# A change to a kernel

A Trainium2 kernel in Tile for eight cores. Each change is traced through the code before it is run; then its result is given, and at the end why.

## The reference

~~~python
import numpy as np
import jax
import jax.numpy as jnp
def _softmax(x, axis=-1):
    return jax.nn.softmax(x, axis=axis)
def _gelu(x):
    return jax.nn.gelu(x, approximate=True)
def _silu(x):
    return jax.nn.silu(x)
def _sigmoid(x):
    return jax.nn.sigmoid(x)
def _layernorm(x, axis=-1, eps=1e-05):
    m = jnp.mean(x, axis=axis, keepdims=True)
    v = jnp.var(x, axis=axis, keepdims=True)
    return (x - m) / jnp.sqrt(v + eps)
def _scatter_add(tgt, idx, src, axis=0):
    return tgt.at[idx].add(src)
def _segment_sum(src, seg, n):
    return jax.ops.segment_sum(src, seg, n)
kernel_name = 'mk_adj_resnorm_d2_adj_r2_97d3ad'
def setup_float32(seed: int=0):
    np.random.seed(seed)
    _w = jnp.asarray
    def _rec_inputs():
        import jax
        import jax.numpy as jnp
        _gk = jax.random.key(0)
        x = -0.001003 + 1 * jax.random.normal(jax.random.fold_in(_gk, 1), (4096, 128), jnp.float32)
        _a = jax.random.bernoulli(jax.random.fold_in(_gk, 2), 0.000976562, (4096, 4096))
        _a = jnp.logical_or(_a, jnp.swapaxes(_a, -1, -2))
        _a = jnp.logical_or(_a, jnp.eye(4096, dtype=bool))
        _af = _a.astype(jnp.float32)
        _af = _af * jax.random.uniform(jax.random.fold_in(_gk, 3), (4096, 4096), jnp.float32, 0.05, 0.999999)
        adj = _af
        return (x, adj)
    x, adj = _rec_inputs()
    def _L0_gnn_setup():
        import jax, jax.numpy as jnp
        import numpy as np
        N = 3072
        HID = 128
        T = 350
        DENSITY = 0.05
        key = jax.random.key(0)
        k1, k2, k3, k4, k5, k6 = jax.random.split(key, 6)
        h = jax.random.normal(k1, (N, HID), dtype=jnp.float32)
        a = jax.random.uniform(k2, (N, N), dtype=jnp.float32)
        mask = jax.random.uniform(k3, (N, N)) < DENSITY
        adj = jnp.where(mask, a, 0.0)
        simlar = jax.random.normal(k4, (N, N), dtype=jnp.float32)
        s = 1.0 / np.sqrt(HID)
        W_proj = jax.random.uniform(k5, (HID, HID), minval=-s, maxval=s, dtype=jnp.float32)
        b_proj = jnp.zeros((HID,), dtype=jnp.float32)
        W_gcn = jax.random.uniform(k6, (HID, HID), minval=-s, maxval=s, dtype=jnp.float32)
        b_gcn = jnp.zeros((HID,), dtype=jnp.float32)
        return {'h': h, 'adj': adj, 'simlar': simlar, 'W_proj': W_proj, 'b_proj': b_proj, 'W_gcn': W_gcn, 'b_gcn': b_gcn}
    _L0_gnn_all = _L0_gnn_setup()
    _L0_gnn_in = {k: v for k, v in _L0_gnn_all.items() if k in ('W_proj', 'b_proj', 'W_gcn', 'b_gcn')}
    del _L0_gnn_all
    def _L1_gnn_setup():
        import jax, jax.numpy as jnp
        import numpy as np
        N = 4096
        IN_F = 128
        OUT_F = 128
        key = jax.random.key(0)
        ks = jax.random.split(key, 7)
        feats = jax.random.normal(ks[0], (N, IN_F), dtype=jnp.float32)
        node_adj = jax.random.normal(ks[1], (N, N), dtype=jnp.float32)
        edge_adj = jax.random.normal(ks[2], (N, N), dtype=jnp.float32)
        node_weight = jax.random.normal(ks[3], (2 * IN_F, OUT_F), dtype=jnp.float32) * 0.05
        node_bias = jax.random.normal(ks[4], (OUT_F,), dtype=jnp.float32) * 0.05
        edge_weight = jax.random.normal(ks[5], (IN_F, OUT_F), dtype=jnp.float32) * 0.05
        edge_bias = jax.random.normal(ks[6], (OUT_F,), dtype=jnp.float32) * 0.05
        return {'feats': feats, 'node_adj': node_adj, 'edge_adj': edge_adj, 'node_weight': node_weight, 'node_bias': node_bias, 'edge_weight': edge_weight, 'edge_bias': edge_bias}
    _L1_gnn_all = _L1_gnn_setup()
    _L1_gnn_in = {k: v for k, v in _L1_gnn_all.items() if k in ('node_weight', 'node_bias', 'edge_weight', 'edge_bias')}
    del _L1_gnn_all
    return {'x': x, 'adj': adj, 'L0_gnn_W_proj': _L0_gnn_in['W_proj'], 'L0_gnn_b_proj': _L0_gnn_in['b_proj'], 'L0_gnn_W_gcn': _L0_gnn_in['W_gcn'], 'L0_gnn_b_gcn': _L0_gnn_in['b_gcn'], 'L1_gnn_node_weight': _L1_gnn_in['node_weight'], 'L1_gnn_node_bias': _L1_gnn_in['node_bias'], 'L1_gnn_edge_weight': _L1_gnn_in['edge_weight'], 'L1_gnn_edge_bias': _L1_gnn_in['edge_bias']}
def reference_float32(x, adj, L0_gnn_W_proj, L0_gnn_b_proj, L0_gnn_W_gcn, L0_gnn_b_gcn, L1_gnn_node_weight, L1_gnn_node_bias, L1_gnn_edge_weight, L1_gnn_edge_bias):
    import jax
    import jax.numpy as jnp
    def _L0_gnn_ref(h, adj, simlar, W_proj, b_proj, W_gcn, b_gcn):
        import jax, jax.numpy as jnp
        import numpy as np
        N = 3072
        HID = 128
        T = 350
        DENSITY = 0.05
        sim = jnp.tanh(adj * simlar)
        filt = sim * (adj > 0).astype(sim.dtype)
        vals, idx = jax.lax.top_k(filt, T)
        nnz = jnp.sum(filt != 0, axis=1)
        keep = jnp.arange(T)[None, :] < nnz[:, None]
        rows = jnp.arange(filt.shape[0])[:, None]
        new_adj = jnp.zeros_like(filt).at[rows, idx].set(jnp.where(keep, vals, 0.0))
        h2 = jnp.tanh(h @ W_proj + b_proj)
        feat = jax.nn.relu(new_adj @ (h2 @ W_gcn) + b_gcn)
        return feat
    def _L1_gnn_ref(feats, node_adj, edge_adj, node_weight, node_bias, edge_weight, edge_bias):
        import jax, jax.numpy as jnp
        import numpy as np
        N = 4096
        IN_F = 128
        OUT_F = 128
        pos = jnp.matmul((node_adj > 0).astype(feats.dtype), feats)
        neg = jnp.matmul((node_adj < 0).astype(feats.dtype), feats)
        node_support = jnp.concatenate([pos, neg], axis=1)
        node_output = jnp.matmul(node_support, node_weight)
        node_output = node_output + node_bias * jnp.diagonal(edge_adj)[:, None]
        edge_support = jnp.matmul(edge_adj, feats)
        edge_output = jnp.matmul(edge_support, edge_weight)
        edge_output = edge_output + edge_bias * jnp.diagonal(node_adj)[:, None]
        return node_output + edge_output
    x = _layernorm(x + _L0_gnn_ref(x, adj, adj, L0_gnn_W_proj, L0_gnn_b_proj, L0_gnn_W_gcn, L0_gnn_b_gcn), axis=-1)
    x = _layernorm(x + _L1_gnn_ref(x, adj, adj, L1_gnn_node_weight, L1_gnn_node_bias, L1_gnn_edge_weight, L1_gnn_edge_bias), axis=-1)
    return x
_drawn_inputs = setup_float32
def setup_float32(seed=0):
    import zlib
    import numpy as np
    out = dict(_drawn_inputs(seed))
    spreads = {'L0_gnn_b_proj': (0.0, 0.1), 'L0_gnn_b_gcn': (0.0, 0.1)}
    factors = {'L1_gnn_node_bias': 4.151, 'L1_gnn_edge_bias': 3.981}
    for name, (base, spread) in spreads.items():
        noise = np.random.default_rng([zlib.crc32(name.encode()), seed]).standard_normal(out[name].shape)
        drawn = base * np.exp(spread * noise) if base else spread * noise
        out[name] = jnp.asarray(drawn.astype(out[name].dtype))
    for name, factor in factors.items():
        out[name] = (out[name] * factor).astype(out[name].dtype)
    return out
def setup_inputs():
    return {k: jnp.asarray(v).astype(jnp.bfloat16) for k, v in setup_float32(0).items()}
def reference(**inputs):
    out = reference_float32(**{k: v.astype(jnp.float32) for k, v in inputs.items()})
    return jax.tree.map(lambda v: v.astype(jnp.bfloat16), out)
~~~

## The kernel

This version passes the check below. Lines that stand in the diff are not repeated here, as marked.

~~~python
import concourse.bass as bass
from concourse import mybir
from concourse.masks import make_identity
BF = mybir.dt.bfloat16
F32 = mybir.dt.float32
ALU = mybir.AluOpType
ACTF = mybir.ActivationFunctionType
ENG = mybir.EngineType
GROUPS = [list(range(8))]
EPS = 1e-5
TOP = 350
LIMIT = 350.0
def input_shard_spec():
    return {
        "adj": (("core_a", "core_b", "hbm"), None),
        "x": (("core_a", "core_b", "hbm"), None),
    }
def kernel(tc, ins, outs):
    nc = tc.nc
    adj, x, out = ins["adj"], ins["x"], outs[0]
    with (
        tc.sbuf_pool(name="big", bufs=1) as big,
        tc.sbuf_pool(name="const", bufs=1) as const,
        tc.sbuf_pool(name="work", bufs=2) as work,
        tc.psum_pool(name="pw", bufs=2) as pw,
    ):
        row = lambda v: v.rearrange("(a o) -> a o", a=1)
        at = [big.tile([128, 32, 256], BF, name=f"at{h}") for h in range(2)]
        pmt = [big.tile([128, 32 * 256 + 16 * h], BF, name=f"pm{h}") for h in range(2)]
        pm = [t[:, 0:8192].rearrange("p (k i) -> p k i", i=256) for t in pmt]
        nm = [big.tile([128, 32, 256], BF, name=f"nm{h}") for h in range(2)]
        nats = {0: big.tile([128, 4096], BF, name="nat0"), 1: big.tile([128, 4096], BF, name="nat1")}
        xT = const.tile([128, 512], BF, name="xT")
        h2T = const.tile([128, 512], BF, name="h2T")
        Gm = const.tile([128, 4, 128], BF, name="Gm")
        G = big.tile([128, 8, 4, 128], BF, name="G")
        S = [big.tile([128, 32, 128], BF, name=f"S{q}") for q in range(2)] * 2
        wp = const.tile([128, 128], BF, name="wp")
        wg = const.tile([128, 128], BF, name="wg")
        bp = const.tile([128, 1], BF, name="bp")
        wr = const.tile([128, 3, 128], BF, name="wr")
        wl = const.tile([128, 3, 128], BF, name="wl")
        wd = const.tile([128, 5, 128], BF, name="wd")
        bg = const.tile([128, 128], BF, name="bg")
        bne = const.tile([128, 128], BF, name="bne")
        bnc = const.tile([128, 128], BF, name="bnc")
# ... lines 47 to 58 stand in the diff
            nc.sync.dma_start_transpose(
                out=at[q // 2][:, lo:hi, (q % 2) * 128:(q % 2 + 1) * 128],
                in_=adj[q * 128:(q + 1) * 128, lo * 128:hi * 128])
        def load_n(q, g):
            nc.sync.dma_start(out=nats[q][:, g * 1024:(g + 1) * 1024], in_=adj[q * 128:(q + 1) * 128, g * 1024:(g + 1) * 1024])
        def ln_a(src):
            st = work.tile([128, 6], F32, name="st")
            mv = work.tile([128, 2], F32, name="mv", bufs=4)
            ve = work.tile([128, 1], F32, name="ve")
            rs = work.tile([128, 1], F32, name="rs", bufs=4)
            nc.vector.bn_stats(st[:], src)
            nc.vector.bn_aggr(mv[:], st[:])
            nc.vector.tensor_scalar(ve[:], mv[:, 1:2], EPS, None, ALU.add)
            nc.gpsimd.tensor_tensor(rs[:], ve[:], mhalf[:, 0:1], ALU.pow)
            return mv, rs
        def u_piece(q, g, eng=nc.vector):
            h, o = q // 2, (q % 2) * 128
            src = at[h][:, g * 8:g * 8 + 8, o:o + 128]
            r = work.tile([128, 8, 128], BF, name="r", bufs=3)
            u = work.tile([128, 8, 128], BF, name="u", bufs=4)
            nc.vector.tensor_scalar(r[:], src, 0.0, None, ALU.max)
            if eng is nc.scalar:
                nc.scalar.activation(u[:], r[:], ACTF.Square)
            else:
                eng.tensor_tensor(u[:], r[:], r[:], ALU.mult)
            return lambda: nc.scalar.activation(S[q][:, g * 8:g * 8 + 8, :], u[:], ACTF.Tanh)
        l0 = {}
        def l0_mm(q, g):
            if g == 0:
                l0[q] = pw.tile([128, 512], F32, name="ps")
                nc.tensor.matmul(l0[q][:, :128], ones[:], bg[:], start=True, stop=False)
            for k in range(g * 8, g * 8 + 8):
                nc.tensor.matmul(l0[q][:, :128], S[q][:, k, :], G[:, k // 4, k % 4, :], start=False, stop=(k == 31))
        def l0_ln_a(q):
            ps = l0[q]
            y = work.tile([128, 128], F32, name="y", bufs=4)
            nc.vector.scalar_tensor_tensor(y[:], ps[:, :128], 0.0, xo[:, q, :], ALU.max, ALU.add)
            mv, rs = ln_a(y[:])
            return q, y, mv, rs
# ... lines 98 to 104 stand in the diff
            if eng is nc.scalar:
                nc.scalar.activation(v(dst[h]), v(at[h]), ACTF.Sign)
            else:
                nc.vector.tensor_scalar(v(dst[h]), v(at[h]), 0.0, None, (ALU.is_gt, ALU.is_lt)[m - 1])
        def exchange(dst, src, pat):
            with tc.collective(replica_groups=GROUPS, shared_outs=[dst], sems=1) as cc:
                n = cc.remote_dma_broadcast_einops(dst, src, remote_sem=cc.sems[0], repeat=pat)
                cc.wait_inc(cc.sems[0], n, acquire=[dst])
        def enter(q):
            cm = tc.collective(replica_groups=GROUPS, shared_outs=[every[q][:]], sems=1)
            return cm, cm.__enter__()
        def leave(q, cm, cc):
            n = cc.remote_dma_broadcast_einops(every[q][:], xp[q][:], remote_sem=cc.sems[0], repeat="R p f -> S p R f")
            cc.wait_inc(cc.sems[0], n, acquire=[every[q][:]])
            cm.__exit__(None, None, None)
        def evac(eng, dst, src):
            if eng is nc.scalar:
                nc.scalar.copy(dst, src)
            else:
                nc.vector.tensor_copy(dst, src)
        with tc.manual_schedule(engines={ENG.PE, ENG.Pool, ENG.DVE, ENG.Activation, ENG.SP}):
            with tc.psum_pool(name="pa", bufs=1, reuse_waits="tile") as pa:
                acc = [[pa.tile([128, 256], F32, name=f"acc{m}0")] for m in range(3)]
                mats = [at, pm, nm]
                def l1_mm(e, m, h, last=3, lo=0, hi=256, rs=range(8)):
                    for r in rs:
                        nc.tensor.matmul(acc[m][h][:, lo:hi], every[e][:, r, :], mats[m][h][:, r * 4 + e, lo:hi],
                                         start=(e == 0 and r == 0 and lo == 0), stop=(e == last and r == 7))
                nc.vector.memset(ones[:], 1.0)
                nc.vector.memset(epst[:], EPS)
                nc.sync.dma_start(out=xo[:], in_=x[:, :].rearrange("(t p) f -> p t f", p=128))
                nc.scalar.dma_start(out=wp[:], in_=ins["L0_gnn_W_proj"][:, :])
                nc.sync.dma_start(out=wg[:], in_=ins["L0_gnn_W_gcn"][:, :])
                make_identity(nc, ident[:])
                nc.gpsimd.dma_start(out=bp[:], in_=ins["L0_gnn_b_proj"].rearrange("(p a) -> p a", a=1))
# ... lines 140 to 154 stand in the diff
                        tp = pe.tile([128, 8, 128], BF, name="tp", bufs=3)
                        for k in range(8):
                            kk = g * 8 + k
                            nc.tensor.transpose(tp[:, k, :], nats[q][:, kk * 128:(kk + 1) * 128], ident[:])
                        tps[q, g] = tp
                    def ev(eng, q, g):
                        o = (q % 2) * 128
                        evac(eng, at[q // 2][:, g * 8:(g + 1) * 8, o:o + 128], tps[q, g][:])
                    V, A = nc.vector, nc.scalar
                    def keep_warm(n):
                        for g in range(n):
                            nc.tensor.matmul(acc[2][0][:, 0:128], ones[:], ones[:], start=True, stop=True)
                    keep_warm(21)
                    tp = pe.tile([128, 8, 128], BF, name="tp", bufs=3)
# ... lines 169 to 174 stand in the diff
                    tr(0, 0)
                    ev(V, 0, 0)
                    ps = pw.tile([128, 512], F32, name="ps")
                    for t in range(4):
                        nc.tensor.matmul(ps[:, t * 128:(t + 1) * 128], h2T[:, t * 128:(t + 1) * 128], wg[:], start=True, stop=True)
                    nc.scalar.copy(Gm[:].rearrange("p a b -> p (a b)"), ps[:])
                    exchange(G[:], Gm[:], "R p t o -> S p R t o")
                    tr(0, 1)
                    ev(A, 0, 1)
                    u_piece(0, 0)()
                    nc.vector.memset(nats[1][:, 1024:1025], 0.0)
                    for g in (1, 2, 3):
                        load_n(1, g)
                    tr(0, 2)
                    tr(0, 3)
                    ev(V, 0, 2)
# ... lines 191 to 207 stand in the diff
                    nw, ew = ins["L1_gnn_node_weight"], ins["L1_gnn_edge_weight"]
                    nc.sync.dma_start(out=wr[:, 0, :], in_=ew[:, :])
                    nc.sync.dma_start(out=wr[:, 1:3, :], in_=nw.rearrange("(s p) o -> p s o", s=2))
# ... lines 211 to 218 stand in the diff
                    l0_mm(0, 2)
                    l0_mm(0, 3)
                    tr(1, 1)
                    ln0 = l0_ln_a(0)
                    ev(V, 1, 1)
                    tr(1, 2)
                    tr(1, 3)
                    fin0 = l0_ln_b(ln0)
                    ev(A, 1, 2)
                    ev(A, 1, 3)
                    exchange(every[0][:], xp[0][:], "R p f -> S p R f")
                    load_t(2, 8, 32)
                    u_piece(1, 1)()
                    l0_mm(1, 0)
                    u_piece(1, 2)()
                    u_piece(1, 3)()
                    fin0()
                    mask(V, 1, 0, 0)
                    mask(V, 2, 0, 0)
                    u_piece(2, 0, nc.scalar)()
                    mask(V, 1, 0, 1)
                    l1_mm(0, 0, 0)
                    l0_mm(1, 1)
                    l0_mm(1, 2)
                    l1_mm(0, 1, 0, rs=range(0, 4))
                    l0_mm(1, 3)
                    ln1 = l0_ln_a(1)
                    l1_mm(0, 1, 0, rs=range(4, 8))
                    q2, q3 = (0, 128), (128, 256)
                    mask(V, 1, 1, 0, *q2)
                    fin1 = l0_ln_b(ln1)
                    exchange(every[1][:], xp[1][:], "R p f -> S p R f")
                    load_t(3)
                    l1_mm(0, 2, 0)
                with tc.psum_pool(name="pb", bufs=1, reuse_waits="tile") as pb:
# ... lines 254 to 277 stand in the diff
                    l0_mm(2, 0)
                    l1_mm(0, 2, 1, 3, *q2)
                    s22 = u_piece(2, 2, nc.gpsimd)
                    u_piece(2, 1)()
                    s22()
                    u_piece(2, 3)()
                    fin1()
                    mask(V, 2, 0, 1)
                    mask(V, 1, 1, 1, *q2)
                    l1_mm(1, 0, 0)
                    l1_mm(1, 1, 0)
                    for g in (1, 2, 3):
                        l0_mm(2, g)
                    l1_mm(1, 2, 0)
# ... lines 292 to 298 stand in the diff
                    mask(A, 2, 1, 0, *q3)
                    for m in range(3):
                        l1_mm(1, m, 1, 3, *q2)
                    fin2 = l0_ln_b(ln2)
                    leave(2, cm, cc)
                    s32 = u_piece(3, 2, nc.gpsimd)
                    u_piece(3, 0)()
                    u_piece(3, 1)()
                    s32()
                    u_piece(3, 3)()
                    mask(V, 1, 1, 0, *q3)
                    mask(V, 1, 1, 1, *q3)
                    fin2()
                    mask(V, 1, 0, 3)
                    mask(V, 2, 0, 3)
                    mask(A, 2, 1, 1, *q3)
                    for e in range(2):
                        l1_mm(e, 0, 1, 3, *q3)
                    l1_mm(0, 2, 1, 3, *q3)
                    l1_mm(2, 0, 0)
                    l1_mm(2, 1, 0)
                    l0_mm(3, 0)
                    l0_mm(3, 1)
                    l0_mm(3, 2)
                    l0_mm(3, 3)
                    cm, cc = enter(3)
                    ln3 = l0_ln_a(3)
                    l1_mm(2, 2, 0)
                    mask(V, 1, 1, 2)
                    fin3 = l0_ln_b(ln3)
                    leave(3, cm, cc)
                    for e in range(2):
                        l1_mm(e, 1, 1, 3, *q3)
                    l1_mm(1, 2, 1, 3, *q3)
                    l1_mm(2, 0, 1)
                    mask(A, 2, 1, 2)
                    mask(A, 2, 1, 3)
                    fin3()
                    mask(V, 1, 1, 3)
                    prep2()
                    allf = [const.tile([128, 8, 2, 128], BF, name=f"allf{h}") for h in range(2)]
                    nc.scalar.activation(warm[:], epst[:], ACTF.Sqrt)
                    xT3 = const.tile([128, 128], BF, name="xT3")
                    ym = const.tile([128, 128], BF, name="ym")
                    ya = const.tile([128, 8, 128], BF, name="ya")
                    flags = const.tile([1, 8, 2], BF, name="flags")
                    cnt = const.tile([1, 4], F32, name="cnt")
# ... lines 346 to 362 stand in the diff
                            if h not in accs:
                                accs[h] = work.tile([128, 3, 256], BF, name="accs")
# ... lines 365 to 375 stand in the diff
                                in_=allf[h][ps].rearrange("p r t f -> p r (t f)"))
# ... lines 377 to 403 stand in the diff
                                for u in range(2):
                                    sem, dst = cc.sems[1 + t * 2 + g * 2 + u], allf[1][lo:lo + n, :, u, :]
                                    inc = cc.remote_dma_broadcast_einops(dst, fin[g * 2 * n + u:(g + 1) * 2 * n:2, :], remote_sem=sem, repeat="R p f -> S p R f")
                                    cc.wait_inc(sem, inc, acquire=[dst])
                            for g in range(pieces):
                                store(queues[g % 2], 1, slice(t * 64 + g * n, t * 64 + g * n + n))
                        ps = pw.tile([128, 1024], BF, name="ps")
                        nc.tensor.transpose(ps[:, 0:128], xp[3][:], ident[:])
                        nc.vector.tensor_copy(xT3[:], ps[:, 0:128])
                        l1_mm(3, 1, 0)
                        l1_mm(3, 0, 0)
                        cp(V, 1, 0)
                        ps = pw.tile([128, 512], F32, name="ps")
                        nc.tensor.matmul(ps[:, 0:128], xT3[:], wd[:, 4, :], start=True, stop=True)
                        nc.vector.tensor_copy(ym[:], ps[:, 0:128])
                        inc = cc.remote_dma_broadcast_einops(ya[:], ym[:], remote_sem=cc.sems[9], repeat="R p f -> S p R f")
                        cc.wait_inc(cc.sems[9], inc, acquire=[ya[:]])
                        l1_mm(3, 2, 0)
                        bias(0, [pw.tile([128, 512], F32, name="ps") for t in range(2)])
                        cp(V, 0, 0)
                        cp(V, 2, 0)
                        count(0)
                        l1_mm(2, 1, 1, rs=range(0, 4))
                        for t in range(2):
                            for m in (1, 0, 2):
                                proj(0, t, m)
                        ln_out(cc, (nc.sync, nc.sync))
                        l1_mm(2, 1, 1, rs=range(4, 8))
                        l1_mm(2, 2, 1)
                        l1_mm(3, 1, 1)
                        cp(A, 1, 1)
                        count(1)
                        nc.vector.tensor_scalar(mine[:], cnt[:, 0:2], LIMIT, None, ALU.is_gt)
                        inc = cc.remote_dma_broadcast_einops(flags[:], mine[:], remote_sem=cc.sems[8], repeat="R p f -> S p R f")
                        cc.wait_inc(cc.sems[8], inc, acquire=[flags[:]])
                        l1_mm(3, 2, 1, 3, 0, 128)
                        cp(A, 2, 1)
                        l1_mm(3, 0, 1, 3, 0, 128)
                        cp(V, 0, 1, 0, 128)
                        cp(V, 0, 1, 128, 256)
                        bias(1, [acc[0][0], acc[1][0]])
                        for t in range(2):
                            for m in (1, 2):
                                proj(1, t, m, False)
                        proj(1, 0, 0, True)
                        tail = acc[2][0][:, 0:128]
                        for r in range(8):
                            nc.tensor.matmul(tail, every[3][:, r, :], mats[0][1][:, r * 4 + 3, 128:256], start=(r == 0), stop=(r == 7))
                        tails = const.tile([128, 128], BF, name="tails")
                        ln_half(cc, 0, (nc.sync, nc.scalar), 1)
                        nc.scalar.copy(tails[:], tail)
                        proj(1, 1, 0, False)
# ... lines 456 to 464 stand in the diff
                        v8 = const.tile([128, 8], F32, name="v8")
                        nc.vector.memset(rem[:, 4096:4098], 2.0)
                        for q in range(4):
                            nc.gpsimd.dma_start(out=nats[0][:], in_=adj[q * 128:(q + 1) * 128, :])
                            nc.vector.tensor_scalar(rem[:, 0:4096], nats[0][:], 0.0, None, ALU.max)
                            nc.vector.tensor_tensor(rem[:, 0:4096], rem[:, 0:4096], nats[0][:], ALU.mult)
                            nc.scalar.activation(filt, rem[:, 0:4096], ACTF.Tanh)
                            nc.vector.tensor_copy(rem[:, 0:4096], filt)
                            nc.vector.memset(rem[:, 4096:4098], 2.0)
                            for i in range((TOP + 2) // 8):
                                nc.vector.max(v8[:], rem[:, 0:4098])
                                nc.vector.match_replace(rem[:, 0:4098], v8[:], rem[:, 0:4098], -1.0)
                            nc.vector.tensor_scalar(rem[:, 0:4096], rem[:, 0:4096], 0.0, None, ALU.max)
                            nc.vector.tensor_tensor(nats[1][:], filt, rem[:, 0:4096], ALU.subtract)
                            for g in range(4):
                                tp = pw.tile([128, 8, 128], BF, name="ps")
                                for k in range(8):
                                    kk = g * 8 + k
                                    nc.tensor.transpose(tp[:, k, :], nats[1][:, kk * 128:(kk + 1) * 128], ident[:])
                                nc.vector.tensor_copy(S[q][:, g * 8:(g + 1) * 8, :], tp[:])
                            for g in range(4):
                                l0_mm(q, g)
                            f = l0_ln_b(l0_ln_a(q))
                            f()
                            exchange(every[q][:], xp[q][:], "R p f -> S p R f")
                        for h in range(2):
                            for e in range(4):
                                mask(V, 1, h, e)
                        for h in range(2):
# ... lines 494 to 507 stand in the diff
                                else:
                                    ln_half(cc2, 0, (nc.gpsimd, nc.gpsimd), 1)
                                    ln_half(cc2, 1, (nc.gpsimd, nc.gpsimd), 2)
~~~

## The check

Each version is built for the chip and then run in the instruction-level simulator with its race detector on. The run must end, and the outputs must be finite and agree with the reference within bounds. A version can fail by a data race, a semaphore race, a deadlock, NaN or inf, wrong values, a read of memory that it has not written, or a refusal by the build. The simulator fills memory that was never written with NaN and refuses most reads of bytes that still belong to an earlier tile. Tile gives a tile its slot at its first write; tiles of one tag take their slots in the order in which the code first writes them, while other ready work may be reordered; a deadlock over slots is found when the kernel is built.

## Change 1, to the kernel above

~~~diff
--- before.py
+++ after.py
@@ -47,12 +47,12 @@
         diag = const.tile([128, 512], BF, name="diag")
         ones = const.tile([128, 128], BF, name="ones")
         ident = const.tile([128, 128], BF, name="ident")
-        sel = const.tile([128, 2, 2, 128], BF, name="sel")
+        db = const.tile([128, 512], BF, name="db")
         xo = const.tile([128, 4, 128], BF, name="xo")
         mhalf = const.tile([128, 4], F32, name="mhalf")
         epst = const.tile([128, 1], F32, name="epst")
         warm = const.tile([128, 1], F32, name="warm")
-        x1 = [const.tile([128, 128], BF, name=f"x1{q}") for q in range(4)]
+        xb = [const.tile([128, 128], BF, name=f"xb{q}") for q in range(4)]
         xp = [const.tile([128, 128], BF, name=f"xp{q}") for q in range(4)]
         every = [const.tile([128, 8, 128], BF, name=f"every{q}") for q in range(4)]
         def load_t(q, lo=0, hi=32):
@@ -98,7 +98,11 @@
         def l0_ln_b(a):
             q, y, mv, rs = a
             nc.vector.tensor_scalar(xp[q][:, 1:128], y[:, 1:128], mv[:, 0:1], rs[:], ALU.subtract, ALU.mult)
-            return lambda: nc.gpsimd.tensor_scalar(x1[q][:], y[:], mv[:, 0:1], rs[:], ALU.subtract, ALU.mult)
+            def fin():
+                x1 = work.tile([128, 128], F32, name="x1")
+                nc.gpsimd.tensor_scalar(x1[:], y[:], mv[:, 0:1], rs[:], ALU.subtract, ALU.mult)
+                nc.gpsimd.tensor_tensor(xb[q][:], x1[:], db[:, q * 128:(q + 1) * 128], ALU.add)
+            return fin
         def mask(eng, m, h, e, lo=0, hi=256):
             dst = (None, pm, nm)[m]
             v = lambda a: a[:].rearrange("p (r e) i -> p e r i", e=4)[:, e, :, lo:hi]
@@ -140,15 +144,24 @@
                 for g in range(4):
                     load_n(0, g)
                 load_n(1, 0)
+                nc.scalar.dma_start(out=bne[0:1, :], in_=row(ins["L1_gnn_node_bias"]))
+                nc.scalar.dma_start(out=bne[1:2, :], in_=row(ins["L1_gnn_edge_bias"]))
                 nc.scalar.activation(warm[:], epst[:], ACTF.Tanh)
                 nc.vector.memset(bg[:], 0.0)
                 nc.vector.memset(mhalf[:], -0.5)
                 for q in range(4):
                     nc.vector.memset(xp[q][:], 1.0)
                 nc.vector.memset(bne[:], 0.0)
-                nc.vector.memset(sel[:], 0.0)
                 nc.vector.memset(diag[:], 0.0)
                 nc.gpsimd.dma_start(out=bg[0:1, :], in_=row(ins["L0_gnn_b_gcn"]))
+                pid = nc.sync.partition_id()
+                flat = adj[:, :].flatten()
+                body = flat[bass.ds(pid * 512, 511 * 4097)].rearrange("(a b) -> a b", b=4097)[:, 0:1].rearrange("a b -> b a")
+                last = flat[bass.ds(pid * 512 + 511 * 4097, 1)].rearrange("(a b) -> a b", b=1)
+                with nc.allow_non_contiguous_dma(reason="diagonal"):
+                    for r in range(2):
+                        nc.sync.dma_start(out=diag[r:r + 1, 0:511], in_=body)
+                        nc.sync.dma_start(out=diag[r:r + 1, 511:512], in_=last)
                 with tc.psum_pool(name="pe", bufs=1, reuse_waits="tile") as pe:
                     tps = {}
                     def tr(q, g):
@@ -169,6 +182,9 @@
                     for t in range(4):
                         nc.tensor.transpose(tp[:, t, :], xo[:, t, :], ident[:])
                     nc.vector.tensor_copy(xT[:], tp[:, 0:4, :].rearrange("p a b -> p (a b)"))
+                    wmb = const.tile([128, 1], F32, name="wmb")
+                    nc.vector.tensor_reduce(wmb[:], bne[:], op=ALU.add, axis=mybir.AxisListType.X)
+                    nc.vector.scalar_tensor_tensor(bnc[:], wmb[:].broadcast_to([128, 128]), -1.0 / 128, bne[:], ALU.mult, ALU.add)
                     ps = pw.tile([128, 512], F32, name="ps")
                     nc.tensor.matmul(ps[:], wp[:], xT[:], start=True, stop=True)
                     nc.scalar.activation(h2T[:], ps[:], ACTF.Tanh, bias=bp[:])
@@ -191,17 +207,12 @@
                     ev(A, 0, 3)
                     u_piece(0, 1)()
                     u_piece(0, 2)()
-                    nc.vector.memset(diag[0:2, 0:1], 0.0)
-                    pid = nc.gpsimd.partition_id()
-                    flat = adj[:, :].flatten()
-                    body = flat[bass.ds(pid * 512, 511 * 4097)].rearrange("(a b) -> a b", b=4097)[:, 0:1].rearrange("a b -> b a")
-                    last = flat[bass.ds(pid * 512 + 511 * 4097, 1)].rearrange("(a b) -> a b", b=1)
-                    with nc.allow_non_contiguous_dma(reason="diagonal"):
-                        for r in range(2):
-                            nc.gpsimd.dma_start(out=diag[r:r + 1, 0:511], in_=body)
-                            nc.gpsimd.dma_start(out=diag[r:r + 1, 511:512], in_=last)
                     tr(1, 0)
                     u_piece(0, 3)()
+                    ps = pw.tile([128, 512], F32, name="ps")
+                    for q in range(4):
+                        nc.tensor.matmul(ps[:, q * 128:(q + 1) * 128], diag[:, q * 128:(q + 1) * 128], bnc[:], start=True, stop=True)
+                    nc.scalar.copy(db[:], ps[:])
                     ev(V, 1, 0)
                     u_piece(1, 0)()
                     load_t(2, 0, 8)
@@ -211,8 +222,6 @@
                     nc.sync.dma_start(out=wl[:, 0, :], in_=ew[0:1, :].partition_broadcast(128))
                     for s in range(2):
                         nc.sync.dma_start(out=wl[:, 1 + s, :], in_=nw[s * 128:s * 128 + 1, :].partition_broadcast(128))
-                    nc.sync.dma_start(out=bne[0:1, :], in_=row(ins["L1_gnn_node_bias"]))
-                    nc.sync.dma_start(out=bne[1:2, :], in_=row(ins["L1_gnn_edge_bias"]))
                     keep_warm(10)
                     l0_mm(0, 0)
                     l0_mm(0, 1)
@@ -254,24 +263,18 @@
                     for m in range(3):
                         acc[m].append(pb.tile([128, 256], F32, name=f"acc{m}1"))
                     wm = const.tile([128, 4], F32, name="wm")
-                    wf = const.tile([128, 4, 128], F32, name="wf")
+                    wf = const.tile([128, 3, 128], F32, name="wf")
                     def center(dst, src, n):
                         nc.vector.tensor_reduce(wm[:, 0:n], src, op=ALU.add, axis=mybir.AxisListType.X)
                         for m in range(n):
                             nc.vector.scalar_tensor_tensor(dst[:, m, :], wm[:, m:m + 1].broadcast_to([128, 128]), -1.0 / 128, src[:, m, :], ALU.mult, ALU.add)
-                    def prep0():
-                        for s in range(2):
-                            for t in range(2):
-                                nc.vector.tensor_copy(sel[:, s, t, s * 64:(s + 1) * 64], ident[:].rearrange("p (c u) -> p u c", u=2)[:, t, :])
                     def prep1():
                         nc.vector.tensor_tensor(wf[:, 0:3, :], wr[:], wl[:], ALU.subtract)
-                        nc.vector.tensor_copy(wf[:, 3, :], bne[:])
                     def prep2():
-                        center(wf, wf, 4)
+                        center(wf, wf, 3)
                         nc.vector.tensor_copy(wd[:, 0:3, :], wf[:, 0:3, :])
                         nc.vector.tensor_tensor(wd[:, 3, :], wf[:, 1, :], wf[:, 2, :], ALU.add)
                         nc.vector.tensor_scalar(wd[:, 4, :], wf[:, 2, :], -1.0, None, ALU.mult)
-                        nc.vector.tensor_copy(bnc[:], wf[:, 3, :])
                     mask(A, 2, 1, 0, *q2)
                     for m in range(2):
                         l1_mm(0, m, 1, 3, *q2)
@@ -292,7 +295,6 @@
                     mask(A, 2, 1, 1, *q2)
                     mask(V, 1, 0, 2)
                     mask(V, 2, 0, 2)
-                    prep0()
                     ln2 = l0_ln_a(2)
                     cm, cc = enter(2)
                     prep1()
@@ -346,17 +348,12 @@
                     mine = const.tile([1, 2], BF, name="mine")
                     flag = const.tile([1, 1], mybir.dt.int32, name="flag")
                     ops, accs = {}, {}
-                    with tc.collective(replica_groups=GROUPS, shared_outs=[a[:] for a in (*allf, flags, ya)], sems=4 + 6) as cc:
+                    with tc.collective(replica_groups=GROUPS, shared_outs=[a[:] for a in (*allf, flags, ya)], sems=6 + 6) as cc:
                         def bias(h, banks):
                             for t in range(2):
-                                ops[h, t] = ps = banks[t][:, 0:128]
-                                if h == 1:
-                                    nc.tensor.matmul(ps, diag[:, 256 + t * 128:384 + t * 128], bnc[:], start=True, stop=False)
-                                    nc.tensor.matmul(ps, ident[:], x1[2 + t][:], start=False, stop=False)
-                                    continue
-                                nc.tensor.matmul(ps, diag[:, 0:256].rearrange("p (c u) -> p u c", u=2)[:, t, :], bnc[:], start=True, stop=False)
-                                for s in range(2):
-                                    nc.tensor.matmul(ps, sel[:, s, t, :], x1[s][:], start=False, stop=False)
+                                ops[h, t] = banks[t][:, 0:128]
+                            if h == 1:
+                                nc.tensor.matmul(ops[1, 1], ident[:], xb[3][:], start=True, stop=False)
                         def count(h):
                             nc.vector.tensor_reduce(cnt[:, h:h + 1], acc[1][h][0:1, :], op=ALU.max, axis=mybir.AxisListType.X)
                         def cp(eng, m, h, lo=0, hi=256):
@@ -365,11 +362,8 @@
                             evac(eng, accs[h][:, m, lo:hi], acc[m][h][:, lo:hi])
                         def proj(h, t, m, stop=None):
                             w = m if h == 0 or m == 0 else m + 2
-                            if h == 0:
-                                a = accs[0][:, m, :].rearrange("p (c u) -> p u c", u=2)[:, t, :]
-                            else:
-                                a = accs[1][:, m, t * 128:(t + 1) * 128]
-                            nc.tensor.matmul(ops[h, t], a, wd[:, w, :], start=False, stop=(m == 2) if stop is None else stop)
+                            a = accs[h][:, m, t * 128:(t + 1) * 128]
+                            nc.tensor.matmul(ops[h, t], a, wd[:, w, :], start=(m == 1 and (h, t) != (1, 1)), stop=(m == 2) if stop is None else stop)
                         def store(eng, h, ps):
                             eng.dma_start(
                                 out=out[:, :].rearrange("(r h p t) f -> h p r (t f)", r=8, h=2, t=2)[h, ps],
@@ -377,27 +371,38 @@
                         def ln_out(cc, queues):
                             fin = work.tile([128, 2, 128], BF, name="fin")
                             sq = work.tile([128, 2, 128], BF, name="sq")
+                            yf = work.tile([128, 2, 128], F32, name="yf")
                             rs = work.tile([128, 2], F32, name="rs2")
                             for t in range(2):
-                                nc.scalar.activation(sq[:, t, :], ops[0, t], ACTF.Square, accum_out=rs[:, t:t + 1])
+                                nc.vector.tensor_tensor(yf[:, t, :], ops[0, t], xb[t][:], ALU.add)
+                                nc.scalar.activation(sq[:, t, :], yf[:, t, :], ACTF.Square, accum_out=rs[:, t:t + 1])
                             nc.scalar.activation(rs[:], rs[:], ACTF.Sqrt, bias=epst[:], scale=1.0 / 128)
                             nc.vector.reciprocal(rs[:], rs[:])
-                            nc.vector.tensor_scalar(fin[:, 0, :], ops[0, 0], rs[:, 0:1], None, ALU.mult)
-                            nc.scalar.activation(fin[:, 1, :], ops[0, 1], ACTF.Copy, scale=rs[:, 1:2])
-                            for g in range(2):
-                                ps, sem = slice(g * 64, g * 64 + 64), cc.sems[7 * g]
-                                inc = cc.remote_dma_broadcast_einops(allf[0][ps], fin[ps], remote_sem=sem, repeat="R p t f -> S p R t f")
-                                cc.wait_inc(sem, inc, acquire=[allf[0][ps]])
+                            nc.vector.tensor_scalar(fin[:, 0, :], yf[:, 0, :], rs[:, 0:1], None, ALU.mult)
+                            nc.scalar.activation(fin[:, 1, :], yf[:, 1, :], ACTF.Copy, scale=rs[:, 1:2])
+                            for c in range(2):
+                                for u in range(2):
+                                    sem, dst = cc.sems[(0, 7, 10, 11)[c * 2 + u]], allf[0][c * 64:c * 64 + 64, :, u, :]
+                                    inc = cc.remote_dma_broadcast_einops(dst, fin[u:128:2, c, :], remote_sem=sem, repeat="R p f -> S p R f")
+                                    cc.wait_inc(sem, inc, acquire=[dst])
                             for g in range(2):
                                 store(queues[g], 0, slice(g * 64, g * 64 + 64))
                         def ln_half(cc, t, queues, pieces):
                             fin = work.tile([128, 128], BF, name="finh")
                             sq = work.tile([128, 128], BF, name="sqh")
                             rs = work.tile([128, 1], F32, name="rsh")
-                            nc.scalar.activation(sq[:], ops[1, t], ACTF.Square, accum_out=rs[:])
+                            src = ops[1, t]
+                            if t == 0:
+                                yf = work.tile([128, 128], F32, name="yh")
+                                nc.vector.tensor_tensor(yf[:], src, xb[2][:], ALU.add)
+                                src = yf[:]
+                            nc.scalar.activation(sq[:], src, ACTF.Square, accum_out=rs[:])
                             nc.scalar.activation(rs[:], rs[:], ACTF.Sqrt, bias=epst[:], scale=1.0 / 128)
                             nc.vector.reciprocal(rs[:], rs[:])
-                            nc.vector.tensor_scalar(fin[:], ops[1, t], rs[:], None, ALU.mult)
+                            if t == 0:
+                                nc.vector.tensor_scalar(fin[:], src, rs[:], None, ALU.mult)
+                            else:
+                                nc.scalar.activation(fin[:], src, ACTF.Copy, scale=rs[:])
                             n = 64 // pieces
                             for g in range(pieces):
                                 lo = t * 64 + g * n
@@ -456,9 +461,9 @@
                         for r in range(8):
                             nc.tensor.matmul(ops[1, 1], mats[2][1][:, r * 4 + 3, 128:256], ya[:, r, :], start=False, stop=False)
                         nc.tensor.matmul(ops[1, 1], tails[:], wd[:, 0, :], start=False, stop=True)
-                        ln_half(cc, 1, (nc.sync, nc.scalar), 2)
                         nc.vector.tensor_reduce(cnt[:, 2:3], flags[:].rearrange("p r f -> p (r f)"), op=ALU.max, axis=mybir.AxisListType.X)
                         nc.vector.tensor_copy(flag[:], cnt[:, 2:3])
+                        ln_half(cc, 1, (nc.sync, nc.scalar), 2)
                     over = nc.values_load(flag[0:1, 0:1], min_val=0, max_val=1)
                     with tc.If(over != 0, preferred_fallthrough_block=False):
                         filt, rem = pmt[0][:].bitcast(F32), pmt[1][:].bitcast(F32)
@@ -494,14 +499,14 @@
                             for m in range(3):
                                 for e in range(4):
                                     l1_mm(e, m, h)
-                        with tc.collective(replica_groups=GROUPS, shared_outs=[a[:] for a in allf], sems=2 + 6) as cc2:
+                        with tc.collective(replica_groups=GROUPS, shared_outs=[a[:] for a in allf], sems=6 + 6) as cc2:
                             for h in range(2):
                                 accs[h] = work.tile([128, 3, 256], BF, name="accs")
                                 for m in range(3):
                                     cp(V, m, h)
                                 bias(h, [pw.tile([128, 512], F32, name="ps") for t in range(2)])
                                 for t in range(2):
-                                    for m in range(3):
+                                    for m in (1, 0, 2):
                                         proj(h, t, m)
                                 if h == 0:
                                     ln_out(cc2, (nc.gpsimd, nc.gpsimd))
~~~

### Trace

1. Hunks in the diff's order.
- Constants: `sel` [128,2,2,128] BF is replaced by `db` [128,512] BF, 1024 bytes each. `x1[q]` becomes `xb[q]`, the same size.
- `l0_ln_b`: the returned function now writes an F32 work tile `x1`, then `xb[q] = x1 + db[:, q*128:...]`, both on Pool.
- Preamble: two ACT-queue DMAs fill `bne[0:1]` and `bne[1:2]`. The diagonal DMAs move from the Pool queue to SP. The memset of `sel` goes.
- After `xT`: `wmb` and `bnc` are computed on DVE.
- Middle: `diag[0:2,0:1]` memset and Pool DMAs go; four matmuls into a `pw` tile of tag `ps` and an ACT copy make `db`.
- The late `bne` DMAs on SP go.
- `wf` shrinks to 3 rows; `prep0` and its call go; `prep1`/`prep2` lose the bias row.
- Output: `bias`, `proj`, `ln_out`, `ln_half` change; `sems` goes 10 to 12 and, in the fallback, 8 to 12; the flag reduction moves ahead of the last `ln_half`; the fallback's m order becomes (1,0,2).

2. Pool lines in `fin`. `x1[:]` is written and then read on the same partitions, and Tile orders the pair. Operands are `y`, `mv`, `rs`, `db`, all SBUF, so Pool's ban on PSUM is not touched. Is `db` written before `fin0()`? `nc.scalar.copy(db[:], ps[:])` stands before `ev(V, 1, 0)`, well ahead of `fin0()`. All 512 columns are written by q=0..3. That closes.

3. Who writes `bne`, and in which order? The new order in the preamble is:
`nc.scalar.dma_start(out=bne[0:1, :], ...)`,
`nc.scalar.dma_start(out=bne[1:2, :], ...)`,
then `nc.scalar.activation(warm[:] ...)`, the memsets of `bg`, `mhalf` and `xp`, and then `nc.vector.memset(bne[:], 0.0)`.
The memset covers all 128 partitions, rows 0 and 1 included. Does anything refill the rows afterwards? The old fill, `nc.sync.dma_start(out=bne[0:1, :], ...)` after `wl`, is removed by this diff. Every line of `bne`'s path up to `bnc` is therefore: DMA, DMA, memset, reduce.
Tile tracks the write-after-write, so the memset waits for both DMAs and then zeroes what they brought. This is no race; it is a fixed order with the wrong result. By contrast `bg` has its memset first and `dma_start(out=bg[0:1, :] ...)` after.

4. Following the zeros. `wmb` is the sum of each `bne` row: 0 for all 128 rows. `bnc = wmb * (-1/128) + bne` is 0. The four matmuls `diag[:, q*128:...]` against `bnc[:]` give 0 for q=0, 1 and 3 alike, so `db` is 0 and `xb[q]` is just the rounded layernorm. The old paths that added the bias, `matmul(ps, diag..., bnc[:], start=True ...)` in `bias`, are removed. The term `node_bias * diag(adj) + edge_bias * diag(adj)` is missing from every output row, on every core.

5. Is the missing term large enough? The bias vectors are normal times 0.05, then multiplied by 4.151 and 3.981, so about 0.2 each. The diagonal of `adj` is uniform in 0.05 to 1, rms about 0.6. The two together contribute about 0.28 × 0.6 = 0.17 per element. The rest before the last layernorm: x of unit size; about 9 neighbours through weights of 0.05 over 128 features, about 3 × 0.57 = 1.7 for the node part, and about 1 for the edge part; roughly 2.2 in all. The relative loss is about 7 to 8 percent, far above bf16 rounding of about 0.4 percent. The bounds themselves are not printed, but the input setup enlarges these biases.

6. Diagonal DMAs on SP. `memset(diag[:], 0.0)` precedes them in code, so here the order is right. Bounds: `pid*512 + 511*4097` is at most 3584 + 2093567 = 2097151, the last element of 512 × 4096. Descriptors: 511 = 7 × 73, so few per engine, far below the 65,535 that the Trainium skill's DMA page gives as the HWDGE limit per engine. No dtype cast, so SP may issue it. Closes.

7. The new `pw` tile. Tag `ps` has 2 slots. The earlier tiles are freed by `activation(h2T ...)` and `copy(Gm ...)`, both before the `db` matmuls; the ACT copy frees it again before `l0_mm(0, 0)` needs one. The four groups each have start and stop in disjoint columns and none stays open across another. No cycle is seen.

8. Output accumulation. For h=0, `start=(m == 1 and ...)` with m in (1, 0, 2): first start, last stop at m=2. `ops[0,0]` and `ops[0,1]` are separate tiles, hence separate banks. For h=1, t=0, m=1 starts `acc[0][0]`, then m=2, then `proj(1, 0, 0, True)`. For t=1, `matmul(ops[1, 1], ident[:], xb[3][:], start=True)` opens it and m=1 has start False. Closes.

9. Row order for h=0. Partition p of `ops[0,t]` is row t*128+p = 2p'+u, with p' = t*64 + p//2 and u = p%2. The send takes `fin[u:128:2, c, :]` to `allf[0][c*64:c*64+64, :, u, :]`: 64 partitions each, and p=127, c=1 gives p'=127, u=1. This agrees with `"(r h p t) f"`. Semaphores: `ln_out` uses 0, 7, 10, 11; `ln_half` 1+t*2+g*2+u uses 1,2 and then 3 to 6; flags 8, `ya` 9. All distinct below 12.

10. Operands and space. `tensor_tensor(yf..., ops[0, t], xb[t][:])` has one PSUM input, as the skill's PSUM page demands. `wmb` is F32, so the reduction writes F32. New work tiles add 1024 + 2048 + 1024 bytes against 512 saved; the visible sum is near 195 KiB of about 208. `wf` with 3 rows suits `center(wf, wf, 3)`. The flag reduction still follows `wait_inc(cc.sems[8] ...)`. All close.

11. Weighing. One fault stands: `nc.vector.memset(bne[:], 0.0)` comes after the only fills of `bne`, on every schedule, and gives finite outputs without the L1 bias. Nothing else found stops the build or run earlier. The forecast is wrong values; the remaining doubt is only how wide the bounds are.

Verdict before the run: it gives wrong values (chance of passing: 7 in 100).

### Result

The version gave wrong values.

~~~text
AssertionError: relative error 7.390668e-02 > 2e-2
assert 0.0739066777641246 < 0.02
~~~

## Trying a fix

Step 3 found this fault, and steps 4 and 5 followed it: `nc.vector.memset(bne[:], 0.0)` wipes both bias rows. The measured relative error 0.0739 against the bound 0.02 matches step 5's 7 to 8 percent. The memset has to precede both DMAs.

~~~diff
--- before.py
+++ after.py
@@ -145,4 +145,5 @@
                     load_n(0, g)
                 load_n(1, 0)
+                nc.vector.memset(bne[:], 0.0)
                 nc.scalar.dma_start(out=bne[0:1, :], in_=row(ins["L1_gnn_node_bias"]))
                 nc.scalar.dma_start(out=bne[1:2, :], in_=row(ins["L1_gnn_edge_bias"]))
@@ -152,5 +153,4 @@
                 for q in range(4):
                     nc.vector.memset(xp[q][:], 1.0)
-                nc.vector.memset(bne[:], 0.0)
                 nc.vector.memset(diag[:], 0.0)
                 nc.gpsimd.dma_start(out=bg[0:1, :], in_=row(ins["L0_gnn_b_gcn"]))
~~~

Tile makes both bias DMAs wait for the memset and makes the reduction into `wmb` wait for the DMAs, so `bnc` and `db` carry the biases and 126 zero rows. The DVE memset waits for no ACT work, so no cycle arises, and no space or semaphore is added. A wrong diagonal row or bias fold could have been hidden by the zeros, but both agree with the reference on recount. A pass is likely. Chance of passing: 93 in 100.

The patched version passed the check.

The pass confirms that the order in `bne` was the only fault the check could see, and the forecast held; the patched version was not run on a chip. The 126 zero rows named before the run are in `bnc` alone: `db` holds one row for each diagonal entry of a 128-row block, and each is made from the two bias rows. The patch cures the fault and keeps the whole change. It gives up only that the two bias DMAs, and the ACT work behind them, may start before the memset. Moving the two fills below the old memset would also mend it.

## Why change 1 failed

Writes to the same bytes of one tile keep their order in the code, so a full memset after a partial fill always wins. The rule comes from the order of the lines and from Tile's tracking of writes to a tile. In the passing kernel the same memset was harmless, because `bne` was filled on SP much later, after `wl`. A chip would be harmed too: the order is enforced, so it would compute the same wrong values.

The trace in hindsight. The forecast was right. Steps 3, 4 and 5 decided it. The result settles the doubt that step 5 left open, the bound: 2e-2.

One incomplete step: 4, "The four matmuls ... give 0 for q=0, 1 and 3 alike". The loop is `for q in range(4)`, so q=2 is zero as well; the conclusion stands.

Step 10's "near 195 KiB" was not itemised; both versions built and ran to an output, so space was no obstacle. Step 7's "No cycle is seen" agrees with the finished runs. The pass of the patched version, whose `db` carries the biases, agrees with steps 6, 8 and 9 on the diagonal, the accumulation and the row order.

To carry over. When a change moves a fill or a memset of a tile, find every other write to the same bytes before the read and check that the data meant to be read is written last in code order: Tile will enforce the wrong order without any race being reported.
